# A change to a kernel

A Trainium2 kernel in raw Bass. Each change is traced through the code before it is run; then its result is given, and at the end why.

## The inputs

From the reference program:

~~~python
kernel_name = 'mk_macaron_d1_jaxref_r8_ea3fe9'
_drawn_inputs = setup_inputs
def setup_inputs(seed: int=0):
    np.random.seed(seed)
    _w = jnp.asarray
    def _L0_attn_setup():
        import jax, jax.numpy as jnp
        import numpy as np
        import math
        WINDOW = 64
        N_HEAD = 16
        key = jax.random.key(seed)
        ks = jax.random.split(key, 5)
        B, L, D = (2, 512, 128)
        s = 0.02
        return {'x': jax.random.normal(ks[0], (B, L, D), dtype=jnp.float32), 'Wq': jax.random.normal(ks[1], (D, D), dtype=jnp.float32) * s, 'bq': jnp.zeros((D,), jnp.float32), 'Wk': jax.random.normal(ks[2], (D, D), dtype=jnp.float32) * s, 'bk': jnp.zeros((D,), jnp.float32), 'Wv': jax.random.normal(ks[3], (D, D), dtype=jnp.float32) * s, 'bv': jnp.zeros((D,), jnp.float32), 'Wo': jax.random.normal(ks[4], (D, D), dtype=jnp.float32) * s, 'bo': jnp.zeros((D,), jnp.float32)}
    _L0_attn_in = _L0_attn_setup()
    def _L0_ffn_setup():
        import jax, jax.numpy as jnp
        import numpy as np
        B, L, D = (2, 128, 128)
        HID, E, K = (256, 8, 2)
        key = jax.random.key(seed)
        ks = jax.random.split(key, 4)
        std = 0.02
        return {'x': jax.random.normal(ks[0], (B, L, D), dtype=jnp.float32), 'router_scale': jnp.ones((D,), dtype=jnp.float32), 'router_w': jax.random.normal(ks[1], (D, E), dtype=jnp.float32) * std, 'gating_w': jax.random.normal(ks[2], (E, 2, HID, D), dtype=jnp.float32) * std, 'linear_w': jax.random.normal(ks[3], (E, HID, D), dtype=jnp.float32) * std, 'per_expert_scale': jnp.ones((E,), dtype=jnp.float32)}
    _L0_ffn_in = _L0_ffn_setup()
    _d = {'L0_attn_x': _L0_attn_in['x'], 'L0_attn_Wq': _L0_attn_in['Wq'], 'L0_attn_bq': _L0_attn_in['bq'], 'L0_attn_Wk': _L0_attn_in['Wk'], 'L0_attn_bk': _L0_attn_in['bk'], 'L0_attn_Wv': _L0_attn_in['Wv'], 'L0_attn_bv': _L0_attn_in['bv'], 'L0_attn_Wo': _L0_attn_in['Wo'], 'L0_attn_bo': _L0_attn_in['bo'], 'L0_ffn_router_scale': _L0_ffn_in['router_scale'], 'L0_ffn_router_w': _L0_ffn_in['router_w'], 'L0_ffn_gating_w': _L0_ffn_in['gating_w'], 'L0_ffn_linear_w': _L0_ffn_in['linear_w'], 'L0_ffn_per_expert_scale': _L0_ffn_in['per_expert_scale']}
    _x0 = _d['L0_attn_x']
    _d['L0_attn_x'] = jax.random.normal(jax.random.fold_in(jax.random.key(seed), 1), (16, 256, 128), dtype=_x0.dtype)
    del _x0
    return _d
def setup_inputs(seed=0):
    import zlib
    import numpy as np
    out = dict(_drawn_inputs(seed))
    spreads = {'L0_attn_bq': (0.0, 0.8),
     'L0_attn_bk': (0.0, 0.8),
     'L0_attn_bv': (0.0, 0.381),
     'L0_attn_bo': (0.0, 0.1),
     'L0_ffn_router_scale': (1.0, 0.6),
     'L0_ffn_per_expert_scale': (1.0, 0.6)}
    factors = {'L0_attn_Wq': 8.0,
     'L0_attn_Wk': 8.0,
     'L0_attn_Wv': 8.0,
     'L0_ffn_router_w': 8.0,
     'L0_ffn_gating_w': 8.0,
     'L0_ffn_linear_w': 8.0}
    for name, (base, spread) in spreads.items():
        noise = np.random.default_rng([zlib.crc32(name.encode()), seed]).standard_normal(out[name].shape)
        drawn = base * np.exp(spread * noise) if base else spread * noise
        out[name] = jnp.asarray(drawn.astype(out[name].dtype))
    for name, factor in factors.items():
        out[name] = (out[name] * factor).astype(out[name].dtype)
    return out
~~~

## The kernel

This version passes the check below. Parts that the changes do not touch are left out, as marked.

~~~python
from contextlib import ExitStack
import concourse.bass as bass
from concourse import mybir
F32 = mybir.dt.float32
I32 = mybir.dt.int32
U32 = mybir.dt.uint32
ALU = mybir.AluOpType
ACT = mybir.ActivationFunctionType
AX_X = mybir.AxisListType.X
P = 128
NSEQ, L, D = 16, 256, 128
T = NSEQ * L // P
TG = 4
GROUPS = T // TG
H, DH, W = 16, 8, 64
C = L // W
TS = L // P
ROWS32 = 32
HG = P // ROWS32
# ... lines 20 to 26 stand in the diff
EW = GW + 2 * D
REGION = NSEQ * L + P
RING = 4
XRING = 2 * RING
# ... lines 31 to 36 stand in the diff
BOUNDED = "computed on chip from counts that add up to the tokens"
SCALE = float(DH) ** -0.5
LN_EPS, RMS_EPS = 1e-5, 1e-6
def need(eng, sem, value):
    if not (isinstance(value, int) and value <= 0):
        eng.wait_ge(sem, value)
class Steps:
    def __init__(self, eng, sem):
        self.eng, self.sem, self.base, self.n = eng, sem, 0, 0
# ... lines 46 to 49 left out
    def later(self, ins):
        self.n += 1
        ins.then_inc(self.sem, 1)
    def wait(self):
        self.eng.wait_ge(self.sem, self.base + self.n)
# ... lines 55 to 60 left out
def macaron(nc, x, wq, bq, wk, bk, wv, bv, wo, bo, rscale, rw, experts, pes, consts, picks, out):
    xs = nc.dram_tensor("xs_rows", [ROWS, D + 1], F32, kind="Internal").ap()
    ys = nc.dram_tensor("ys_rows", [TOPK * NSEQ * L + FILLERS * P, D], F32, kind="Internal").ap()
# ... lines 64 to 66 left out
    with ExitStack() as ctx:
        def sb(name, shape, dt=F32):
            return ctx.enter_context(nc.sbuf_tensor(name, shape, dt))
        def sem(name):
            return ctx.enter_context(nc.semaphore(name))
        X = sb("X", [P, T, D])
# ... lines 73 to 85 left out
        IDN, BEFORE, ONES, HMASK, IOTA, REG0, KTH, SIOTA, TRI, SROW, TOKEN, FROW = parts
# ... lines 87 to 97 left out
        NHALF, REPS, EULER = sb("NHALF", [P, T]), sb("REPS", [P, T]), sb("EULER", [P, T])
        FILL = sb("FILL", [P, FILLERS, D + 1])
        ALL, LN, RT = [{m: sb(f"{m}_{which}", [P, n]) for m in ("mean", "var", "vareps", "rstd", "msq", "stok", "shift")}
# ... lines 101 to 103 left out
        XN = sb("XN", [P, TOPK, GROUPS, TG, D + 1])
        XNT = sb("XNT", [P, TG * P])
# ... lines 106 to 109 left out
        DL, EX, WZ = sb("DL", [P, T]), sb("EX", [P, T]), sb("WZ", [P, T])
        OHP, PK = sb("OHP", [P, TOPK, TG, E]), sb("PK", [P, TOPK * T])
        BT = sb("BT", [P, TG + 1, E])
        PX = sb("PX", [P, 2 * TG, E])
        POSM = sb("POSM", [P, TG, E])
        OHD = sb("OHD", [P, TOPK * T, E])
        ROWF = sb("ROWF", [P, TOPK, TG])
        IDX = sb("IDX", [P, GROUPS, TOPK, TG], U32)
        YG = sb("YG", [P, TOPK, TG, D])
# ... lines 119 to 124 stand in the diff
        XST = [sb(f"XST{i}", [P, P]) for i in range(2)]
        GA = [sb(f"GA{i}", [P, HID]) for i in range(2)]
        AV = [sb(f"AV{i}", [P, HID]) for i in range(2)]
        WG = [sb(f"WG{i}", [P, GW]) for i in range(2)]
        YO = sb("YO", [P, XRING, D])
        XA = sb("XA", [P, TG, D])
        XAT = sb("XAT", [P, L])
        PS = ctx.enter_context(nc.psum_tensor("PS", [P, 8, 512], F32))
# ... lines 133 to 138 left out
        ROUTER = [PS[:, 4, :], PS[:, 5, :], PS[:, 6, :]]
        x_loaded = [sem(f"x_loaded{h}") for h in range(PARTS)]
# ... lines 141 to 143 left out
        dve_step, act_step, pool_step = sem("dve_step"), sem("act_step"), sem("pool_step")
        var_ready, rstd_ready, stok_ready = sem("var_ready"), sem("rstd_ready"), sem("stok_ready")
        diff_ready, exp_ready = sem("diff_ready"), sem("exp_ready")
        xn_ready, rt_done, xnt_ready = sem("xn_ready"), sem("rt_done"), sem("xnt_ready")
# ... lines 148 to 154 stand in the diff
        ys_out = [sem(f"ys_out{i}") for i in range(XRING)]
        xt_done, xst_ready, h_done = sem("xt_done"), sem("xst_ready"), sem("h_done")
        gelu_done, av_ready, wg_ready = sem("gelu_done"), sem("av_ready"), sem("wg_ready")
        y_done, yo_ready = sem("y_done"), sem("yo_ready")
# ... lines 159 to 161 left out
        fill_ready, xn2_ready = sem("fill_ready"), sem("xn2_ready")
# ... lines 163 to 173 left out
        stored, groups_sent, tiles_sent = sem("stored"), sem("groups_sent"), sem("tiles_sent")
# ... lines 175 to 192 left out
        def _(sp):
            for h in range(PARTS):
                sp.dma_start(X[:, part_tiles(h), :], x_tiles[:, part_tiles(h), :]).then_inc(x_loaded[h], 16)
            for dst, src in ((CN, consts), (RS, rscale), (RW, rw), (PES, pes), (WQ, wq), (WK, wk), (WV, wv),
                             (BQ, bq), (BK, bk), (BV, bv), (BO, bo)):
                sp.dma_start(dst[:, :], src).then_inc(w_loaded, 16)
            sp.dma_start(WO[:, :], wo).then_inc(w_loaded, 16)
            sp.dma_start(PICKS[:, :], picks).then_inc(picks_loaded, 16)
            sp.dma_start(EXP[:, :], experts).then_inc(e_loaded, 16)
            sp.wait_ge(fill_ready, 1)
            sp.dma_start(xs[E * REGION:ROWS, :].rearrange("(n p) d -> p n d", p=P), FILL[:, E:, :]).then_inc(xs_zeroed, 16)
            def row_at(reg, entry, high):
# ... lines 205 to 234 stand in the diff
                sp.dma_start(VM[W:P, s % 2, 2, :], VM[0:W, s % 2, 1, :]).then_inc(vm_ready[s % 2], 16)
            load_results(0)
            for i in range(-LEAD, T):
                if (g := group(i, 8)) is not None and g + 1 < GROUPS:
                    sp.wait_ge(yg_used, g + 1)
# ... lines 240 to 246 stand in the diff
            with sp.Fori(0, GROUPS - 1) as g:
                sp.wait_ge(combined, (g + 1) * TG)
                sp.dma_start(out_tiles[:, tiles(g), :], X[:, tiles(g), :]).then_inc(stored, 16)
            for h in range(2):
                t = (GROUPS - 1) * TG + h * TG // 2
                sp.wait_ge(combined, t + TG // 2)
                sp.dma_start(out_tiles[:, t:t + TG // 2, :], X[:, t:t + TG // 2, :]).then_inc(stored, 16)
            sp.wait_ge(stored, 16 * (GROUPS + 1))
        @block.gpsimd
        def _(pool):
            pool.memset(FILL[:, :, :], 0.0).then_inc(pool_consts, 1)
# ... lines 258 to 265 left out
            def router_scales(st, at, done):
                rstd, msq, stok, n = st["rstd"][:, at], st["msq"][:, at], st["stok"][:, at], at.stop - at.start
                pool.tensor_tensor(rstd, st["vareps"][:, at], NHALF[:, 0:n], ALU.pow).then_inc(rstd_ready, 1)
                pool.wait_ge(rstd_ready, done + 1)
                step(pool.tensor_tensor(msq, rstd, rstd, ALU.mult))
# ... lines 271 to 298 stand in the diff
            for h in range(PARTS):
# ... lines 300 to 306 stand in the diff
                    t = s * TS + a
                    need(pool, r2_done, t - QRING + 1)
                    for h in range(2):
                        q = QS[:, s % 2, a * P + h * W:a * P + (h + 1) * W]
                        ins = pool.tensor_tensor(QM[:, t % QRING, h, :, :], q.unsqueeze(1).broadcast_to([P, HQ, W]),
# ... lines 312 to 318 left out
            def output_bias(g):
                pool.wait_ge(xa_ready, g + 1)
                pool.wait_ge(bo_ready, 1)
                pool.tensor_tensor(X[:, tiles(g), :], X[:, tiles(g), :],
                                   BO[:, :].unsqueeze(1).broadcast_to([P, TG, D]), ALU.add).then_inc(bo_added, 1)
            def scales_of(g):
                pool.wait_ge(var_ready, PARTS + g + 1)
                router_scales(RT, slice(0, TG), PARTS + g)
            def attend(i):
# ... lines 328 to 332 left out
                    output_bias(g)
                if (g := group(i, -7)) is not None:
                    scales_of(g)
# ... lines 336 to 351 stand in the diff
            offsets = [pe.alloc_register(f"weight_offset{r}") for r in range(RING)]
            def transposes_of_router(k, place, bank):
                pe.wait_ge(xn_ready, TG * (k + 1))
                need(pe, xnt_ready, k)
                for i in range(TG):
                    ins = pe.transpose(bank[:, i * P:(i + 1) * P], XN[:, 0, place, i, 0:D], IDN)
                ins.then_inc(rt_done, 1)
            def logits(k, bank):
                need(pe, lg_used, k)
                pe.wait_ge(xnt_ready, k + 1)
                for i in range(TG):
                    ins = pe.matmul(bank[:, i * E:(i + 1) * E], XNT[:, i * P:(i + 1) * P], RWS[:, :],
                                    start=True, stop=True)
                ins.then_inc(lg_done, 1)
            def prefixes(k, bank):
                need(pe, px_used, k)
                pe.wait_ge(ind_ready, k + 1)
                ind = IND[:, :, :].rearrange("p t e -> p (t e)")
                pe.matmul(bank[:, 0:TG * E], BEFORE, ind, start=True, stop=True)
                pe.matmul(bank[:, TG * E:2 * TG * E], ONES, ind, start=True, stop=True).then_inc(px_done, 1)
            def ffn(ph):
                b = SLOTS * ph
                pe.wait_ge(table_ready, ph + 1)
                def transpose_in(s, r, rounds):
                    pe.wait_ge(xs_in[r], 16 * (rounds + 1 + SLOTS // XRING * ph))
                    pe.transpose(XTP[r % 2], XS[:, r, 0:D], IDN).then_inc(xt_done, 1)
                def load_offset(s, r):
                    pe.load(offsets[r % RING], WOFI[0:1, bass.ds(s, 1)])
                def gates(s, r):
                    pe.wait_ge(xst_ready, b + s + 1)
                    pe.wait_ge(wg_ready, b + s + 1)
                    for c in range(GW // P):
                        ins = pe.matmul(HPS[r % 2][:, c * P:(c + 1) * P], WG[r % 2][:, c * P:(c + 1) * P],
                                        XST[r % 2][:, :], start=True, stop=True)
                    ins.then_inc(h_done, 1)
                def down(s, r):
                    pe.wait_ge(av_ready, b + s + 1)
                    if isinstance(s, int) and s == SLOTS - 1:
                        pe.wait_ge(yo_ready, b + s - 1)
                    o = nc.s_assert_within(pe.snap(offsets[r % RING]), min_val=0, max_val=(E - 1) * EW,
                                           skip_runtime_bounds_check_because=BOUNDED)
                    for c in range(2):
# ... lines 394 to 401 stand in the diff
                    gates(s, r)
                    if not (isinstance(s, int) and s == 0):
                        down(s - 1, (r - 1) % XRING)
                    load_offset(s, r)
# ... lines 406 to 416 stand in the diff
                return slice(a * ROWS32, (a + 1) * ROWS32)
            def window(t, a, v):
                first = max(t % TS * 2 + v // 2 - 1, 0) * W
                return K[strip(a), t // TS % 2, first:first + 2 * W]
# ... lines 421 to 577 left out
            pe.matmul(M1[:, 0:D], BVB[:, :], WO[:, :], start=True, stop=True).then_inc(bvo_done, 1)
# ... lines 579 to 586 left out
            need(pe, px_used, GROUPS)
            pe.wait_ge(bo_ready, 1)
            pe.wait_ge(e_loaded, 16)
# ... lines 590 to 598 stand in the diff
            def router_rows(k, place, bank):
                act.wait_ge(rt_done, k + 1)
                need(act, lg_done, k)
                act.copy(XNT[:, :], bank).then_inc(xnt_ready, 1)
                act.copy(XN[:, 1, place, :, 0:D], XN[:, 0, place, :, 0:D]).then_inc(xn2_ready, 1)
            def ffn(ph):
                b = SLOTS * ph
                def rows(s, r):
                    act.wait_ge(xt_done, b + s + 1)
                    need(act, h_done, b + s - 1)
                    act.copy(XST[r % 2][:, :], XTP[r % 2]).then_inc(xst_ready, 1)
                def gelu(s, r):
                    act.wait_ge(h_done, b + s + 1)
                    need(act, av_ready, b + s - 1)
                    act.activation(GA[r % 2][:, :], HPS[r % 2][:, 0:HID], ACT.Gelu_apprx_tanh).then_inc(gelu_done, 1)
                def step(s, r):
# ... lines 615 to 625 stand in the diff
                    step(s, s % RING)
            def spread_values(s):
                to = VM[:, s % 2, 0:TS, :].rearrange("p a (x c) -> p (a x) c", c=ROWS32)[:, :, 0:DH]
# ... lines 629 to 631 left out
            def stage(i):
                s, odd = i // TS + 1, i % TS
                if odd:
# ... lines 635 to 638 left out
                    if seq(s + 1):
                        act.copy(XAT[:, :], M0[:, L:2 * L]).then_inc(xat_ready, 1)
                elif seq(s):
# ... lines 642 to 645 left out
                    act.activation(K[:, s % 2, :], M0[:, L:2 * L], ACT.Identity, bias=BK[:, :]).then_inc(k_ready, 1)
# ... lines 647 to 653 left out
            def attend(i):
# ... lines 655 to 660 left out
                if moved(i):
# ... lines 662 to 664 left out
                    act.copy(MOP[i % 2][:, :, :].rearrange("p n q -> p (n q)")[:, parts], M0[:, parts]).then_inc(mt_ready, 1)
# ... lines 666 to 677 left out
            with act.Fori(1, GROUPS) as k:
                router_rows(k, k, ROUTER[0])
            ffn(0)
            act.wait_ge(act_step, 2)
# ... lines 682 to 688 stand in the diff
            for g in range(DIRECT, GROUPS):
                act.wait_ge(results_in[g], 16 * TOPK)
                for i in range(TG):
                    act.mul(XN[:, 0, g, i, 0:D], XN[:, 0, g, i, 0:D], CW[:, g * TG + i, 0:1]).then_inc(weighted, 1)
        @block.vector
        def _(dve):
# ... lines 695 to 699 left out
            def moments(st, at, sign=1.0):
                n = at.stop - at.start
                m0, q0, m1, q1 = (BST[:, 0:n, i] for i in (1, 2, 4, 5))
                step.wait()
# ... lines 704 to 712 left out
            def rows_of(k, g, place, st, column):
                for c in range(TOPK):
                    step.later(dve.tensor_scalar(XN[:, c, place, :, D].bitcast(U32), TOKEN[:, tiles(g)],
                                                 float(c * NSEQ * L), None, ALU.add))
                for i in range(TG):
                    normalise(XN[:, 0, place, i, 0:D], g * TG + i, st, column(i)).then_inc(xn_ready, 1)
            def normalise(dst, t, st, a):
                return dve.tensor_scalar(dst, X[:, t, :], st["mean"][:, a], st["rstd"][:, a],
                                         ALU.subtract, ALU.mult)
            def scale_logits(k, stok, bank):
# ... lines 723 to 758 stand in the diff
                step(dve.tensor_scalar(WZ[:, :], EX[:, :], 1.0, None, ALU.add))
                step(dve.reciprocal(WZ[:, :], WZ[:, :]))
                step(dve.scalar_tensor_tensor(out=CW[:, :, 0], in0=PK[:, 0:T], scalar=0.5, in1=WZ[:, :],
                                              op0=ALU.mult, op1=ALU.mult))
# ... lines 763 to 796 stand in the diff
                    dve.wait_ge(gelu_done, b + s + 1)
                    need(dve, y_done, b + s - 1)
                    dve.tensor_tensor(AV[r % 2][:, :], HPS[r % 2][:, HID:GW], GA[r % 2][:, :], ALU.mult)\
                        .then_inc(av_ready, 1)
                def gate_columns(s, r):
                    dve.load(offsets[r % RING], WOFI[0:1, bass.ds(s, 1)])
                    o = nc.s_assert_within(dve.snap(offsets[r % RING]), min_val=0, max_val=(E - 1) * EW,
                                           skip_runtime_bounds_check_because=BOUNDED)
                    dve.tensor_copy(WG[r % 2][:, :], EXP[:, bass.ds(o, GW)]).then_inc(wg_ready, 1)
                def result(s, r, i):
                    dve.wait_ge(y_done, b + s + 1)
                    need(dve, ys_out[r], 16 * (i + SLOTS // XRING * ph))
                    dve.tensor_copy(YO[:, r, :], YPS[r % 2]).then_inc(yo_ready, 1)
                def ffn_round(i):
                    for r in range(XRING):
                        s = i * XRING + r
                        fixed = isinstance(s, int)
                        if not (fixed and s + 1 >= SLOTS):
                            gate(s + 1, r + 1)
# ... lines 816 to 829 stand in the diff
                dve.wait_ge(yg_in, 16 * TOPK * (g + 1))
                for c in range(TOPK):
                    for i in range(TG):
                        last = c == TOPK - 1 and i == TG - 1
                        if i == 0 or last:
                            step.wait()
# ... lines 836 to 840 left out
            def combine_last():
                def first_sums(g):
                    dve.wait_ge(results_in[g], 16 * TOPK)
# ... lines 844 to 860 left out
            def attend(i):
# ... lines 862 to 876 left out
                if blk(i - 2):
# ... lines 878 to 880 left out
                    dve.tensor_tensor(OS[:, :, :], o[:, :, 0:DH], RD[:, :].unsqueeze(2).broadcast_to([P, H, DH]),
                                      ALU.mult).then_inc(os_ready, 1)
                if blk(i - 4):
# ... lines 884 to 886 left out
                    dve.tensor_tensor(X[:, t, :], X[:, t, :], MOP[i % 2][:, 2, :], ALU.add).then_inc(res_done, 1)
                if (g := group(i, 8)) is not None:
                    combine(g)
                if (g := group(i, -7)) is not None:
                    dve.wait_ge(res_done, (g + 1) * TG)
                    row_stats(g, BST)
                    moments(RT, slice(0, TG)).then_inc(var_ready, 1)
                if (g := group(i, -10)) is not None:
# ... lines 895 to 904 stand in the diff
            for b in MB:
                step.later(dve.memset(b[:, :].rearrange("p (a c) -> p a c", c=ROWS32)[:, :, KINDS:KINDS + 1], 1.0))
# ... lines 907 to 912 left out
            def first_rows(k):
                dve.wait_ge(rstd_ready, k * PARTS // GROUPS + 1)
                rows_of(k, k, k, ALL, lambda i: slice(k * TG + i, k * TG + i + 1))
            def first_route(k):
# ... lines 917 to 923 stand in the diff
                rows_in_regions(k, k, k)
            for h in range(PARTS - 1):
                part_stats(h)
            dve.wait_ge(w_loaded, 16 * WEIGHT_LOADS)
            dve.tensor_copy(BVB[:, :], BV[:, :].broadcast_to([P, P])).then_inc(bv_spread, 1)
            step(dve.tensor_copy(BT[:, 0, :], REG0))
            dve.wait_ge(pool_consts, 1)
            dve.tensor_copy(FILL[:, :, D].bitcast(U32), FROW).then_inc(fill_ready, 1)
            dve.tensor_scalar(RWS[:, :], RW[:, :], RS[:, :], float(D) ** -0.5, ALU.mult, ALU.mult).then_inc(consts_set, 1)
            first_rows(0)
            first_rows(1)
            part_stats(PARTS - 1)
            for k in range(GROUPS):
                first_route(k)
# ... lines 938 to 949 stand in the diff
            combine_last()
def kernel(L0_attn_x, L0_attn_Wq, L0_attn_bq, L0_attn_Wk, L0_attn_bk, L0_attn_Wv, L0_attn_bv, L0_attn_Wo,
# ... lines 952 to 960 left out
    part, n_k = np.arange(P), TG * GROUPS + 1
# ... lines 962 to 990 left out
~~~

## The check

Each version is built for the chip and then run in the instruction-level simulator with its race detector on. The run must end, and the outputs must be finite and agree with the reference within bounds. A version can fail by a data race, a semaphore race, a deadlock, NaN or inf, wrong values, a read of memory that it has not written, or a refusal by the build. The simulator fills memory that was never written with NaN and refuses most reads of bytes that still belong to an earlier tile. The race detector takes semaphore waits and drains, with what follows from them, as order. Queue order serves between TensorE's matmuls and transposes, except in the row-tile case below; on another engine it does not order a compute instruction's write after an earlier compute instruction's read, whatever the distance. It also counts as data races, when nothing orders them, two engines on one PSUM bank and 32-partition quadrant, reads included; two matmuls from different row tiles of one tiling mode into one bank and quadrant; and two Pool instructions in which different Q7 cores both read or both write the same 16 partitions, the cores being counted from each operand's start partition. A wait on an engine's compute instruction covers its earlier compute instructions. Most reads of SBUF or PSUM bytes last written under another tensor's name are refused, padding included.

## Change 1, to the kernel above

~~~diff
--- before.py
+++ after.py
@@ -20,7 +20,7 @@
 HQ = H // HG
 KINDS = 4
 QRING = 4
-LEAD, TAIL = 8, 8
+LEAD = 8
 MASKED = -1e9
 E, HID, TOPK = 8, 256, 2
 GW = 2 * HID
@@ -31,6 +31,9 @@
 SLOTS = -(-((NSEQ * L * TOPK + E * (P - 1)) // P) // XRING) * XRING
 SPARE = SLOTS - NSEQ * L * TOPK // P + 1
 ROWS = E * REGION + SPARE * P
+LATE = 2
+EARLY = (TOPK * (GROUPS - LATE) * TG - (E - 1)) // XRING * XRING
+SIDE = T + 4
 FILLERS = E + SPARE
 PARTS = 4
 DIRECT = 2
@@ -119,6 +122,7 @@
         CNT, NT, END = sb("CNT", [P, E]), sb("NT", [P, E]), sb("END", [P, E])
         CMP = sb("CMP", [P, E * (TG * GROUPS + 1)])
         SLT = sb("SLT", [P, SLOTS * E])
+        USED, CHG = sb("USED", [P, E + 1]), sb("CHG", [P, E])
         EID, ST0 = sb("EID", [P, SLOTS]), sb("ST0", [P, SLOTS])
         ROWI, WOFI, TAILI = sb("ROWI", [P, SLOTS], I32), sb("WOFI", [P, SLOTS], I32), sb("TAILI", [P, E], I32)
         XS = sb("XS", [P, XRING, D + 1])
@@ -148,7 +152,7 @@
         lg_done, ind_ready, px_done = sem("lg_done"), sem("ind_ready"), sem("px_done")
         lg_used, px_used = sem("lg_used"), sem("px_used")
         idx_ready = sem("idx_ready")
-        scattered = sem("scattered")
+        scattered, late_scattered = sem("scattered"), sem("late_scattered")
         tails_ready = sem("tails_ready")
         table_ready, tails_zeroed = sem("table_ready"), sem("tails_zeroed")
         xs_in = [sem(f"xs_in{i}") for i in range(XRING)]
@@ -205,30 +209,53 @@
                 sp.load(reg, entry)
                 return nc.s_assert_within(sp.snap(reg), min_val=0, max_val=high, skip_runtime_bounds_check_because=BOUNDED)
             row_regs = [sp.alloc_register(f"row{r}") for r in range(XRING)]
-            def ffn(ph):
-                sp.wait_ge(tails_ready, ph + 1)
+            def load(i, r, ph):
+                need(sp, ys_out[r], 16 * (i + SLOTS // XRING * ph))
+                row = row_at(row_regs[r], ROWI[0:1, bass.ds(i * XRING + r, 1)], ROWS - P)
+                sp.dma_start(XS[:, r, :], xs[bass.ds(row, P), :]).then_inc(xs_in[r], 16)
+            def zero_tail(e):
+                r = row_at(tail_reg, TAILI[0:1, e:e + 1], ROWS - P)
+                sp.dma_start(xs[bass.ds(r, P), :], FILL[:, e, :]).then_inc(tails_zeroed, 16)
+            tail_reg = sp.alloc_register("tail")
+            def results_out(ph):
+                for r in range(XRING):
+                    sp.wait_ge(ys_out[r], 16 * (SLOTS // XRING) * (ph + 1))
+            def first_ffn():
+                sp.wait_ge(tails_ready, 1)
                 for e in range(E):
-                    r = row_at(row_regs[e], TAILI[0:1, e:e + 1], ROWS - P)
-                    sp.dma_start(xs[bass.ds(r, P), :], FILL[:, e, :]).then_inc(tails_zeroed, 16)
-                sp.wait_ge(table_ready, ph + 1)
-                sp.wait_ge(tails_zeroed, 16 * E * (ph + 1))
+                    zero_tail(e)
+                sp.wait_ge(table_ready, 1)
+                sp.wait_ge(tails_zeroed, 16 * E)
                 sp.wait_ge(xs_zeroed, 16)
-                sp.wait_ge(scattered, 16 * TG * TOPK * GROUPS * (ph + 1))
-                def load(i, r):
-                    need(sp, ys_out[r], 16 * (i + SLOTS // XRING * ph))
-                    row = row_at(row_regs[r], ROWI[0:1, bass.ds(i * XRING + r, 1)], ROWS - P)
-                    sp.dma_start(XS[:, r, :], xs[bass.ds(row, P), :]).then_inc(xs_in[r], 16)
+                sp.wait_ge(scattered, 16 * TG * TOPK * GROUPS)
                 for r in range(XRING):
-                    load(0, r)
+                    load(0, r, 0)
                 with sp.Fori(1, SLOTS // XRING) as i:
                     for r in range(XRING):
-                        load(i, r)
-                for r in range(XRING):
-                    sp.wait_ge(ys_out[r], 16 * (SLOTS // XRING) * (ph + 1))
+                        load(i, r, 0)
+                results_out(0)
+            def last_ffn():
+                sp.wait_ge(table_ready, 2)
+                sp.wait_ge(scattered, 16 * TG * TOPK * (2 * GROUPS - LATE))
+                tails_round = EARLY // XRING - 1
+                for i in range(tails_round + 1):
+                    if i == tails_round:
+                        sp.wait_ge(tails_ready, 2)
+                    for r in range(XRING):
+                        load(i, r, 1)
+                        if i == tails_round:
+                            zero_tail(r)
+                sp.wait_ge(table_ready, 3)
+                sp.wait_ge(tails_zeroed, 2 * 16 * E)
+                sp.wait_ge(late_scattered, 16 * TG * TOPK * LATE)
+                with sp.Fori(EARLY // XRING, SLOTS // XRING) as i:
+                    for r in range(XRING):
+                        load(i, r, 1)
+                results_out(1)
             def load_results(g):
                 for c in range(TOPK):
                     sp.dma_start(YG[:, c, :, :], ys_tiles[:, c, tiles(g), :]).then_inc(yg_in, 16)
-            ffn(0)
+            first_ffn()
             def middle_values(s):
                 sp.wait_ge(v_ready, s + 1)
                 sp.dma_start(VM[0:W, s % 2, 2, :], VM[W:P, s % 2, 0, :]).then_inc(vm_ready[s % 2], 16)
@@ -240,7 +267,7 @@
                     load_results(g + 1)
                 if i % TS == 1 and seq(i // TS + 1):
                     middle_values(i // TS + 1)
-            ffn(1)
+            last_ffn()
             for g in range(GROUPS):
                 for c in range(TOPK):
                     sp.dma_start(XN[:, c, g, :, 0:D], ys_tiles[:, c, tiles(g), :]).then_inc(results_in[g], 16)
@@ -271,28 +298,45 @@
                 step(pool.tensor_tensor(msq, msq, st["var"][:, at], ALU.mult))
                 step(pool.tensor_tensor(msq, msq, REPS[:, 0:n], ALU.add))
                 pool.tensor_tensor(stok, msq, NHALF[:, 0:n], ALU.pow).then_inc(stok_ready, 1)
-            def exponentials(ph):
-                pool.wait_ge(diff_ready, GROUPS * (ph + 1))
-                pool.tensor_tensor(EX[:, :], EULER[:, :], DL[:, :], ALU.pow).then_inc(exp_ready, 1)
+            def exponentials(ph, at):
+                pool.wait_ge(diff_ready, GROUPS * ph + at.stop // TG)
+                pool.tensor_tensor(EX[:, at], EULER[:, at], DL[:, at], ALU.pow).then_inc(exp_ready, 1)
             def start_route(k):
                 pool.wait_ge(idx_ready, k + 1)
                 pool.wait_ge(xn2_ready, k + 1)
                 pool.sem_inc(groups_sent, 1)
-            def send_tile(place, i):
+            def send_tile(place, i, done):
                 for c in range(TOPK):
                     pool.indirect_dma_start(xs, bass.IndirectOffsetOnAxis(ap=IDX[:, place, c, i:i + 1], axis=0),
-                                            XN[:, c, place, i, :], None).then_inc(scattered, 16)
+                                            XN[:, c, place, i, :], None).then_inc(done, 16)
             def route(k, place):
                 start_route(k)
                 for i in range(TG):
-                    send_tile(place, i)
+                    send_tile(place, i, scattered)
             def results(ph):
-                with pool.Fori(0, SLOTS // XRING) as i:
+                def send(i, r):
+                    pool.wait_ge(yo_ready, SLOTS * ph + i * XRING + r + 1)
+                    pool.sem_inc(tiles_sent, 1)
+                    pool.indirect_dma_start(ys, bass.IndirectOffsetOnAxis(ap=XS[:, r, D:D + 1].bitcast(U32), axis=0),
+                                            YO[:, r, :], None).then_inc(ys_out[r], 16)
+                fixed = 4 if ph else 0
+                for i in range(fixed):
                     for r in range(XRING):
-                        pool.wait_ge(yo_ready, SLOTS * ph + i * XRING + r + 1)
-                        pool.sem_inc(tiles_sent, 1)
-                        pool.indirect_dma_start(ys, bass.IndirectOffsetOnAxis(ap=XS[:, r, D:D + 1].bitcast(U32), axis=0),
-                                                YO[:, r, :], None).then_inc(ys_out[r], 16)
+                        send(i, r)
+                        late_rows(i * XRING + r)
+                with pool.Fori(fixed, SLOTS // XRING) as i:
+                    for r in range(XRING):
+                        send(i, r)
+            def late_rows(s):
+                g = GROUPS - LATE
+                if s in (1, 3, 5):
+                    send_tile(g, (s + 1) // 2, late_scattered)
+                if s == 8:
+                    exponentials(1, slice((g + 1) * TG, T))
+                if s == 20:
+                    start_route(GROUPS + g + 1)
+                if s in (20, 22, 24, 26):
+                    send_tile(g + 1, s // 2 - 10, late_scattered)
             def part_scales(h):
                 pool.wait_ge(var_ready, h + 1)
                 router_scales(ALL, part_tiles(h), h)
@@ -300,7 +344,7 @@
                 part_scales(h)
             for k in range(GROUPS):
                 route(k, k)
-            exponentials(0)
+            exponentials(0, slice(0, T))
             def mask_queries(s):
                 pool.wait_ge(q_ready, s + 1)
                 for a in range(TS):
@@ -336,16 +380,12 @@
                 g, part = divmod(i - 11, TG)
                 if 0 <= g < GROUPS - 1:
                     if part == 0:
+                        exponentials(1, slice(g * TG, (g + 1) * TG))
                         start_route(GROUPS + g)
-                    send_tile(g, part)
-                elif g == GROUPS - 1 and part == 0:
-                    start_route(GROUPS + g)
-                    for part in range(TG):
-                        send_tile(g, part)
+                    send_tile(g, part, scattered if g < GROUPS - LATE else late_scattered)
             results(0)
-            for i in range(-LEAD, T + TAIL):
+            for i in range(-LEAD, SIDE):
                 attend(i)
-            exponentials(1)
             results(1)
         @block.tensor
         def _(pe):
@@ -394,8 +434,18 @@
                         ins = pe.matmul(YPS[r % 2], AV[r % 2][:, c * P:(c + 1) * P],
                                         EXP[:, bass.ds(o + (GW + c * D), D)], start=(c == 0), stop=(c == 1))
                     ins.then_inc(y_done, 1)
+                def late_routing(s):
+                    k, g = 2 * GROUPS - 1, GROUPS - 1
+                    if s == 2:
+                        transposes_of_router(k, g, ROUTER[0])
+                    if s == 4:
+                        logits(k, ROUTER[1])
+                    if s == 13:
+                        prefixes(k, ROUTER[1][:, L:])
                 def step(i, r):
                     s = i * XRING + r
+                    if ph == 1 and isinstance(s, int):
+                        late_routing(s)
                     last = isinstance(s, int) and s == SLOTS - 1
                     if not last:
                         transpose_in(s + 1, (r + 1) % XRING, i + (r + 1) // XRING)
@@ -406,11 +456,18 @@
                     if last:
                         down(s, r)
                 transpose_in(0, 0, 0)
-                for r in range(XRING):
-                    step(0, r)
-                with pe.Fori(1, SLOTS // XRING - 1) as i:
+                fixed, early = (2, EARLY // XRING) if ph else (1, SLOTS // XRING - 1)
+                for i in range(fixed):
                     for r in range(XRING):
                         step(i, r)
+                with pe.Fori(fixed, early) as i:
+                    for r in range(XRING):
+                        step(i, r)
+                if ph == 1:
+                    pe.wait_ge(table_ready, 3)
+                    with pe.Fori(early, SLOTS // XRING - 1) as i:
+                        for r in range(XRING):
+                            step(i, r)
                 for r in range(XRING):
                     step(SLOTS // XRING - 1, r)
             def strip(a):
@@ -590,9 +647,9 @@
             ffn(0)
             pe.wait_ge(yo_ready, SLOTS)
             pe.wait_ge(picks_loaded, 16)
-            for i in range(-LEAD, T + TAIL):
+            for i in range(-LEAD, SIDE):
                 attend(i)
-            pe.wait_ge(px_used, 2 * GROUPS)
+            pe.wait_ge(px_used, 2 * GROUPS - 1)
             ffn(1)
         @block.scalar
         def _(act):
@@ -615,11 +672,18 @@
                     if not (isinstance(s, int) and s == SLOTS - 1):
                         rows(s + 1, r + 1)
                     gelu(s, r)
+                    if ph == 1 and isinstance(s, int) and s == 2:
+                        act.wait_ge(rt_done, 2 * GROUPS)
+                        act.wait_ge(lg_done, 2 * GROUPS - 1)
+                        act.copy(XNT[:, :], ROUTER[0]).then_inc(xnt_ready, 1)
+                    if ph == 1 and isinstance(s, int) and s == 6:
+                        act.copy(XN[:, 1, GROUPS - 1, :, 0:D], XN[:, 0, GROUPS - 1, :, 0:D]).then_inc(xn2_ready, 1)
                 act.activation(TINY[:, :], BQ[:, :], ACT.Gelu_apprx_tanh).then_inc(act_step, 1)
                 rows(0, 0)
-                for s in range(RING):
-                    step(s, s)
-                with act.Fori(1, SLOTS // RING - 1) as i:
+                fixed = 2 if ph else 1
+                for s in range(fixed * RING):
+                    step(s, s % RING)
+                with act.Fori(fixed, SLOTS // RING - 1) as i:
                     for r in range(RING):
                         step(i * RING + r, r)
                 for s in range(SLOTS - RING, SLOTS):
@@ -682,7 +746,7 @@
             act.activation(TINY[:, :], BQ[:, :], ACT.Exp).then_inc(act_step, 1)
             act.wait_ge(act_step, 3)
             act.wait_ge(vm_zeroed, 2)
-            for i in range(-LEAD, T + TAIL):
+            for i in range(-LEAD, SIDE):
                 attend(i)
             ffn(1)
             act.wait_ge(cw_ready, 1)
@@ -723,36 +787,50 @@
                 dve.wait_ge(lg_done, k + 1)
                 dve.tensor_tensor(LGS[:, :, :], bank[:, 0:TG * E].rearrange("p (t e) -> p t e", e=E),
                                   stok.unsqueeze(2).broadcast_to([P, TG, E]), ALU.mult).then_inc(lg_used, 1)
-            def choose(k, g):
+            def largest(g):
                 for i in range(TG):
                     step.later(dve.max(TOP[:, i, :], LGS[:, i, :]))
+            def which(g):
                 step.wait()
                 dve.tensor_tensor(DL[:, tiles(g)], TOP[:, :, 1], TOP[:, :, 0], ALU.subtract).then_inc(diff_ready, 1)
                 for i in range(TG):
                     step.later(dve.max_index(TIX[:, i, :], TOP[:, i, :], LGS[:, i, :]))
+            def one_hot(g):
                 step.wait()
                 step(dve.tensor_copy(IXF[:, :, :], TIX[:, :, 0:TOPK].rearrange("p t c -> p c t")))
                 for c in range(TOPK):
                     step.later(dve.tensor_tensor(OH[:, c, tiles(g), :], IOTA.unsqueeze(1).broadcast_to([P, TG, E]),
                                                  IXF[:, c, :].unsqueeze(2).broadcast_to([P, TG, E]), ALU.is_equal))
+            def counted(g):
                 step.wait()
                 dve.tensor_tensor(IND[:, :, :], OH[:, 0, tiles(g), :], OH[:, 1, tiles(g), :], ALU.add).then_inc(ind_ready, 1)
+            def choose(g):
+                largest(g)
+                which(g)
+                one_hot(g)
+                counted(g)
             def take_prefixes(k, bank):
                 dve.wait_ge(px_done, k + 1)
                 dve.tensor_copy(PX[:, :, :], bank[:, 0:2 * TG * E].rearrange("p (t e) -> p t e", e=E)).then_inc(px_used, 1)
             def rows_in_regions(k, g, place):
                 dve.wait_ge(px_used, k + 1)
+                add_prefixes()
+                positions(g)
+                row_numbers(place)
+            def add_prefixes():
                 for i in range(TG):
                     step(dve.tensor_tensor(BT[:, i + 1, :], PX[:, TG + i, :], BT[:, i, :], ALU.add))
+            def positions(g):
                 step(dve.tensor_tensor(POSM[:, :, :], PX[:, 0:TG, :], BT[:, 0:TG, :], ALU.add))
                 step.later(dve.tensor_copy(BT[:, 0, :], BT[:, TG, :]))
                 for c in range(TOPK):
                     step.later(dve.tensor_tensor(OHP[:, c, :, :], OH[:, c, tiles(g), :], POSM[:, :, :], ALU.mult))
+            def row_numbers(place):
                 step.wait()
                 step(dve.tensor_reduce(ROWF[:, :, :], OHP[:, :, :, :], AX_X, ALU.add))
                 dve.tensor_scalar(IDX[:, place, :, :], ROWF[:, :, :], 0.0, None, ALU.add).then_inc(idx_ready, 1)
             def weigh(ph):
-                dve.wait_ge(exp_ready, ph + 1)
+                dve.wait_ge(exp_ready, GROUPS * ph + 1)
                 step(dve.tensor_tensor(OHD[:, :, :], OH[:, :, :, :].rearrange("p c t e -> p (c t) e"),
                                        PES[:, :].unsqueeze(1).broadcast_to([P, TOPK * T, E]), ALU.mult))
                 step(dve.tensor_reduce(PK[:, :], OHD[:, :, :], AX_X, ALU.add))
@@ -763,34 +841,108 @@
                 step(dve.tensor_tensor(WZ[:, :], WZ[:, :], EX[:, :], ALU.mult))
                 step(dve.scalar_tensor_tensor(out=CW[:, :, 1], in0=PK[:, T:2 * T], scalar=0.5, in1=WZ[:, :],
                                               op0=ALU.mult, op1=ALU.mult))
-            def table(ph):
-                n = TG * GROUPS + 1
+            def counts():
+                step.wait()
+                step(dve.tensor_tensor(CNT[:, :], BT[:, 0, :], REG0, ALU.subtract))
+            def tails():
                 step.wait()
                 dve.tensor_copy(TAILI[:, :], BT[:, 0, :]).then_inc(tails_ready, 1)
-                step(dve.tensor_tensor(CNT[:, :], BT[:, 0, :], REG0, ALU.subtract))
-                cmp = CMP[:, :].rearrange("p (e k) -> p e k", k=n)
-                step(dve.tensor_tensor(cmp, CNT[:, :].unsqueeze(2).broadcast_to([P, E, n]),
-                                       KTH.rearrange("p (e k) -> p e k", k=n), ALU.is_gt))
+            def tiles_of_experts(whole):
+                n = TG * GROUPS + 1
+                kth = KTH.rearrange("p (e k) -> p e k", k=n)
+                first, than = (1, ALU.is_ge) if whole else (0, ALU.is_gt)
+                cmp = CMP[:, :].rearrange("p (e k) -> p e k", k=n)[:, :, first:n]
+                step(dve.tensor_tensor(cmp, CNT[:, :].unsqueeze(2).broadcast_to([P, E, n - first]), kth[:, :, first:n], than))
                 step(dve.tensor_reduce(NT[:, :], cmp, AX_X, ALU.add))
+            def ends():
                 tri = CMP[:, 0:E * E].rearrange("p (e f) -> p e f", f=E)
                 step(dve.tensor_tensor(tri, NT[:, :].unsqueeze(1).broadcast_to([P, E, E]),
                                        TRI.rearrange("p (e f) -> p e f", f=E), ALU.mult))
                 step(dve.tensor_reduce(END[:, :], tri, AX_X, ALU.add))
-                slt = SLT[:, :].rearrange("p (s e) -> p s e", e=E)
-                step(dve.tensor_tensor(slt, SIOTA.rearrange("p (s e) -> p s e", e=E),
-                                       END[:, :].unsqueeze(1).broadcast_to([P, SLOTS, E]), ALU.is_ge))
-                step(dve.tensor_reduce(EID[:, :], slt, AX_X, ALU.add))
-                step(dve.tensor_tensor(slt, slt, NT[:, :].unsqueeze(1).broadcast_to([P, SLOTS, E]), ALU.mult))
-                step(dve.tensor_reduce(ST0[:, :], slt, AX_X, ALU.add))
-                step(dve.tensor_tensor(ST0[:, :], SROW, ST0[:, :], ALU.subtract))
-                step(dve.tensor_scalar(ST0[:, :], ST0[:, :], float(P), None, ALU.mult))
-                step(dve.scalar_tensor_tensor(out=ST0[:, :], in0=EID[:, :], scalar=float(REGION), in1=ST0[:, :],
+            def slot_view(n):
+                return SLT[:, 0:n * E].rearrange("p (s e) -> p s e", e=E)
+            def experts_of_slots(n):
+                step(dve.tensor_tensor(slot_view(n), SIOTA[:, 0:n * E].rearrange("p (s e) -> p s e", e=E),
+                                       END[:, :].unsqueeze(1).broadcast_to([P, n, E]), ALU.is_ge))
+                step(dve.tensor_reduce(EID[:, 0:n], slot_view(n), AX_X, ALU.add))
+            def first_tiles(n, lengths):
+                step(dve.tensor_tensor(slot_view(n), slot_view(n), lengths.unsqueeze(1).broadcast_to([P, n, E]), ALU.mult))
+                step(dve.tensor_reduce(ST0[:, 0:n], slot_view(n), AX_X, ALU.add))
+                step(dve.tensor_tensor(ST0[:, 0:n], SROW[:, 0:n], ST0[:, 0:n], ALU.subtract))
+            def entries(first, n):
+                step(dve.tensor_scalar(ST0[:, 0:n], ST0[:, 0:n], float(P), None, ALU.mult))
+                step(dve.scalar_tensor_tensor(out=ST0[:, 0:n], in0=EID[:, 0:n], scalar=float(REGION), in1=ST0[:, 0:n],
                                               op0=ALU.mult, op1=ALU.add))
-                step(dve.tensor_copy(ROWI[:, :], ST0[:, :]))
-                step(dve.tensor_scalar(EID[:, :], EID[:, :], float(E - 1), float(EW), ALU.min, ALU.mult))
-                dve.tensor_copy(WOFI[:, :], EID[:, :]).then_inc(table_ready, 1)
-                dve.wait_ge(tails_ready, ph + 1)
+                step.later(dve.tensor_copy(ROWI[:, first:first + n], ST0[:, 0:n]))
+                step(dve.tensor_scalar(EID[:, 0:n], EID[:, 0:n], float(E - 1), float(EW), ALU.min, ALU.mult))
+                dve.tensor_copy(WOFI[:, first:first + n], EID[:, 0:n]).then_inc(table_ready, 1)
+            def table_first():
+                tails()
+                counts()
+                tiles_of_experts(False)
+                ends()
+                experts_of_slots(SLOTS)
+                first_tiles(SLOTS, NT[:, :])
+                entries(0, SLOTS)
+                dve.wait_ge(tails_ready, 1)
                 step(dve.tensor_copy(BT[:, 0, :], REG0))
+            def table_early():
+                counts()
+                tiles_of_experts(True)
+                ends()
+                experts_of_slots(EARLY)
+                first_tiles(EARLY, NT[:, :])
+                entries(0, EARLY)
+                used = USED[:, 0:E]
+                step.later(dve.memset(USED[:, E:E + 1], 0.0))
+                step(dve.tensor_tensor(used, NT[:, :], END[:, :], ALU.subtract))
+                step(dve.tensor_scalar(used, used, float(EARLY), 0.0, ALU.add, ALU.max))
+                step(dve.tensor_tensor(used, used, NT[:, :], ALU.min))
+            def table_rest(s):
+                n = SLOTS - EARLY
+                if s == 20:
+                    counts()
+                if s == 21:
+                    tiles_of_experts(False)
+                if s == 22:
+                    step(dve.tensor_tensor(NT[:, :], NT[:, :], USED[:, 0:E], ALU.subtract))
+                    step(dve.tensor_tensor(CHG[:, :], USED[:, 1:E + 1], USED[:, 0:E], ALU.subtract))
+                if s == 23:
+                    ends()
+                if s == 24:
+                    step(dve.tensor_tensor(CHG[:, :], NT[:, :], CHG[:, :], ALU.subtract))
+                if s == 25:
+                    experts_of_slots(n)
+                if s == 26:
+                    first_tiles(n, CHG[:, :])
+                if s == 27:
+                    step(dve.tensor_tensor(ST0[:, 0:n], ST0[:, 0:n], USED[:, 0:1].broadcast_to([P, n]), ALU.add))
+                if s == 28:
+                    entries(EARLY, n)
+            def late_routing(s):
+                k, g = 2 * GROUPS - 1, GROUPS - 1
+                if s == 5:
+                    scale_logits(k, RT["stok"][:, :], ROUTER[1])
+                if s == 6:
+                    dve.wait_ge(lg_used, k + 1)
+                    largest(g)
+                if s == 7:
+                    which(g)
+                if s == 9:
+                    one_hot(g)
+                if s == 11:
+                    counted(g)
+                if s == 14:
+                    take_prefixes(k, ROUTER[1][:, L:])
+                if s == 15:
+                    dve.wait_ge(px_used, k + 1)
+                    add_prefixes()
+                if s == 17:
+                    positions(g)
+                if s == 18:
+                    row_numbers(g)
+                if s == 19:
+                    tails()
             def ffn(ph):
                 b = SLOTS * ph
                 def gate(s, r):
@@ -816,14 +968,24 @@
                         result(s, r, i)
                         if not (fixed and s + 3 >= SLOTS):
                             gate_columns(s + 3, r + 3)
+                        if fixed and ph == 1:
+                            late_routing(s)
+                            table_rest(s)
                 dve.wait_ge(table_ready, ph + 1)
                 dve.wait_ge(e_loaded, 16)
                 gate_columns(0, 0)
                 gate_columns(1, 1)
+                if ph == 1:
+                    dve.wait_ge(rstd_ready, PARTS + GROUPS)
+                    rows_of(2 * GROUPS - 1, GROUPS - 1, GROUPS - 1, RT, lambda a: slice(a, a + 1))
                 gate(0, 0)
                 gate_columns(2, 2)
-                ffn_round(0)
-                with dve.Fori(1, SLOTS // XRING - 1) as i:
+                fixed = 4 if ph else 1
+                for i in range(fixed):
+                    ffn_round(i)
+                if ph == 1:
+                    dve.wait_ge(table_ready, 3)
+                with dve.Fori(fixed, SLOTS // XRING - 1) as i:
                     ffn_round(i)
                 ffn_round(SLOTS // XRING - 1)
             def combine(g):
@@ -895,10 +1057,12 @@
                     dve.wait_ge(stok_ready, PARTS + g + 1)
                     scale_logits(GROUPS + g, RT["stok"][:, :], M1)
                     dve.wait_ge(lg_used, GROUPS + g + 1)
-                    choose(GROUPS + g, g)
+                    choose(g)
                 if (g := group(i, -11)) is not None:
                     take_prefixes(GROUPS + g, M1)
                     rows_in_regions(GROUPS + g, g, g)
+                if i == SIDE - 2:
+                    table_early()
             for b in MB:
                 step.later(dve.memset(b[:, :], 0.0))
             step.wait()
@@ -917,7 +1081,7 @@
                 dve.wait_ge(stok_ready, k * PARTS // GROUPS + 1)
                 scale_logits(k, ALL["stok"][:, tiles(k)], ROUTER[1])
                 dve.wait_ge(lg_used, k + 1)
-                choose(k, k)
+                choose(k)
                 if k + 2 < GROUPS:
                     first_rows(k + 2)
                 take_prefixes(k, ROUTER[2])
@@ -938,12 +1102,11 @@
                 if k == 0:
                     dve.wait_ge(bvo_done, 1)
                     dve.tensor_tensor(BO[:, :], BO[:, :], M1[:, 0:D], ALU.add).then_inc(bo_ready, 1)
-            table(0)
+            table_first()
             ffn(0)
             weigh(0)
-            for i in range(-LEAD, T + TAIL):
+            for i in range(-LEAD, SIDE):
                 attend(i)
-            table(1)
             ffn(1)
             weigh(1)
             dve.sem_inc(cw_ready, 1)
~~~

### Trace

1. The diff, hunk by hunk.
 - Constants: TAIL goes; LATE=2, EARLY and SIDE=T+4 arrive.
 - Buffers USED and CHG, semaphore `late_scattered`.
 - SP: `ffn` splits into `first_ffn` and `last_ffn`, with XS, ROWI, TAILI and xs; the call sites change.
 - Pool: `exponentials` by slices of EX/DL; `send_tile` takes a semaphore; `results` gains `late_rows`; the attend loop ends at SIDE.
 - PE: `late_routing` at s = 2, 4, 13 in ROUTER[0] and ROUTER[1]; the loops split at EARLY; the px_used wait drops by one.
 - ACT: router copies at s = 2 and 6.
 - DVE: `choose` and `rows_in_regions` split; `weigh` waits for another exp_ready count; the table becomes `table_first`, `table_early` and `table_rest`; `late_routing` enters `ffn_round`; `rows_of` for group 7 enters `ffn(1)`; `table_early` is called at i = SIDE-2.

2. Numbers. T=32, GROUPS=8, XRING=8. SLOTS is ceil(9208/128)=72, which is nine rounds. EARLY is (2*6*4-7)//8*8 = 41//8*8 = 40. SIDE=36, so the attend loops end at i=35. USED and CHG add 68 bytes per partition, which is small.

3. Can the early table name a tile that is not complete? `table_early` runs at the end of DVE's attend(34). `rows_in_regions` for g runs at i=11+4g, so g=5 is at 31 and g=6 at 35; BT[:,0] then counts groups 0 to 5. That is 6144 assignments, 48 tiles' worth, and at most 7 are lost to rounding down over 8 experts, so at least 41 full tiles exist for 40 entries. Late rows land at or beyond each count, outside the full tiles. Closed by `first, than = (1, ALU.is_ge)`.

4. Do the scatter counts agree? `scattered` gets 8 groups in phase 0 and groups 0 to 5 in phase 1: 14 groups, and SP waits 16*8*14. `late_scattered` gets g=6 part 0 at i=35, parts 1 to 3 at s = 1, 3, 5, and g=7 at s = 20, 22, 24, 26: eight tiles, 16 DMAs, against `16 * TG * TOPK * LATE` = 256. Equal.

5. Is there a cycle at slot 40? PE's step 39 transposes slot 40, whose load waits for table_ready 3, tails_zeroed 256 and `late_scattered`. DVE posts the table at s=28 and tails at s=19; Pool sends the last late tile after slot 26. SP's round 4 waits for tails_ready 2, which needs only slots loaded by round 2. Nothing waits back on slot 40, so no cycle is seen.

6. exp_ready: one increment in phase 0, then g = 0 to 6 during attend and the slice 28:32 at s=8, eight more. `weigh(1)` waits for 9. For g the Pool waits diff_ready 8+g+1, posted by DVE's `which(g)`, and DVE ran `weigh(0)` before it, so the EX overwrite follows its read. For the slice at s=8 the wait is 16, posted at DVE s=7. This holds.

7. PE and ACT late routing. Transposes at s=2 wait xn_ready 64, from `rows_of` ahead of `gate(0, 0)`. ACT at s=2 waits rt_done 16 and lg_done 15, then posts xnt_ready 16. PE's logits at s=4 wait for that and write ROUTER[1][:, 0:32], bank 5. Prefixes at s=13 write the same bank from column 256, after ind_ready 16, which DVE posts after its own read of the logits. The FFN's bank names are in left-out lines, so overlap of banks 4 and 5 with XTP, HPS or YPS cannot be settled here.

8. DVE's inputs for group 7. Pool's `scales_of(7)` runs at i=35 and calls `router_scales(RT, slice(0, TG), ...)`. Its first `pow` carries `.then_inc(rstd_ready, 1)`. After it come the two multiplications and the addition on msq, and then the `pow` into `stok` with `.then_inc(stok_ready, 1)`. DVE in `ffn(1)` has `dve.wait_ge(rstd_ready, PARTS + GROUPS)`, value 12, before `rows_of`. That covers RT rstd only; the stok write is a later Pool instruction.

9. Who orders the read of stok? In attend the call has `dve.wait_ge(stok_ready, PARTS + g + 1)` in front of `scale_logits`. For g=7 that iteration would be i=38, which SIDE cuts off. The replacement at s=5 is `scale_logits(k, RT["stok"][:, :], ROUTER[1])`, and the function begins with `dve.wait_ge(lg_done, k + 1)` and then reads `stok`. No wait on stok_ready 12 is printed on this path.

10. Could another chain bring Pool's stok write before DVE's read?
 - lg_done 16 comes from PE logits, from xnt_ready 16 (ACT), from rt_done 16 (PE), from xn_ready 64 (DVE), from rstd_ready 12. The chain ends at the instruction before the msq work.
 - Slot loads: SP waits for `scattered` up to group 5, whose part 3 is sent at i=11+23=34, before Pool enters attend(35).
 - Round 0 loads need ys_out 16*9, phase 0 results only. The first wait on a phase 1 Pool send is the load of slot 8, at 16*10. DVE at s=5 has needed `gate(6)` and `result(5)`; the latter comes from PE's step 6, which transposes slot 7 at most.
 - DVE's own `need(dve, ys_out[r], 16 * (i + 9))` in round 0 is again 144, from phase 0.
 - exp_ready and `late_scattered` are awaited only later.
 So no printed path orders the two. The Trainium skill's overview page states that engines run in parallel and synchronize only through semaphores, so being several slots later gives no order.

11. The Pool write itself: after its rstd wait, four small instructions separate rstd from stok, while DVE has several FFN slots to get through. The value would probably be in place when read, so the numbers may well agree; the race detector works on ordering, not on lateness, and these four fp32 columns are the same bytes under one name.

12. Remaining places, briefly. `start_route(15)` at s=20 waits idx_ready 16 (DVE s=18) and xn2_ready 16 (ACT s=6). `entries(EARLY, n)` writes columns 40 to 71 of ROWI and WOFI while other engines read columns below 40; PE waits `table_ready` 3 before its loop from slot 40, as do SP and DVE before they read there. USED[:, E:E+1] is set by memset before CHG reads it. No second fault emerges.

13. Weighing: the counts, tiles and wait cycles close. The unawaited stok read at DVE s=5 is present on every schedule, since no semaphore path covers it. The forecast is a data race on RT's `stok` between Pool's write and DVE's read; the bank placement left open in step 7 is only a possibility and would fall under the same letter.

Verdict before the run: it fails with a data race (chance of passing: 6 in 100).

### Result

The version failed with a data race.

~~~text
RaceCondition: Single-core race (core 0)
READ(stok_rt) without proper synchronization with prior op WRITE(stok_rt) which is Pool instruction #350, but this READ is only synchronized with Pool instructions through #346.
Prior Instruction I-1778 :  PL TensorTensor wait:S[pool_step]>=47 out=[dt.float32@stok_rt_set:[[4, 128], [1, 4]]] in=[dt.float32@msq_rt_set:[[4, 128], [1, 4]], dt.float32@NHALF_set:[[32, 128], [1, 4]]] op=AluOpType.pow  update:S[stok_ready]++1
Current Instruction I-10314 : DVE TensorTensor wait:S[lg_done]>=16 out=[dt.float32@LGS_set:[[32, 128], [1, 32]]] in=[dt.float32@PS_set+2560:[[4096, 128], [1, 32]], dt.float32@stok_rt_set:[[4, 128], [1, 4], [0, 8]]] op=AluOpType.mult  update:S[lg_used]++1
~~~

## Trying a fix

Steps 8 to 10 found this fault: Pool #350 is the `stok` pow posting `stok_ready`, and DVE's I-10314, waiting only `lg_done` 16, reaches Pool #346. Slot 5 needs `stok_ready` 12, which is `PARTS + GROUPS`, before `scale_logits`. The other printed phase 1 call already waits.

~~~diff
--- before.py
+++ after.py
@@ -923,4 +923,5 @@
                 k, g = 2 * GROUPS - 1, GROUPS - 1
                 if s == 5:
+                    dve.wait_ge(stok_ready, PARTS + GROUPS)
                     scale_logits(k, RT["stok"][:, :], ROUTER[1])
                 if s == 6:
~~~

Four part scales and eight group scales post `stok_ready` twelve times, so the new wait covers the last `pow`. Pool posts it in attend(35), before `results(1)`, and needs no phase 1 slot for it, so no cycle arises. No buffer grows. What remains is a hidden second fault: the FFN's PSUM banks against ROUTER[0] and ROUTER[1], or the late scatters beside the early loads. The printed orders elsewhere close, so passing is more likely. Chance of passing: 77 in 100.

The patched version passed the check.

The passed check confirms that the awaited count lets the phase 1 read of `stok` follow its last write, and that no second fault that the check can see was hidden behind it; the patched version was not run on a chip. The added wait is the order that was missing and no more, so it cures the fault. It gives up no part of the change and only holds DVE at slot 5 until Pool's scales are done. The printed code shows no other place to mend.

## Why change 1 failed

The rule that decides the case comes from the check: a wait on an engine's compute instruction covers that instruction and the engine's earlier compute instructions, never later ones. A wait for an intermediate value of `router_scales` therefore says nothing of its last output.

Before the change the loop ran to T + TAIL = 40, so group 7 was handled at i=38 behind `dve.wait_ge(stok_ready, PARTS + g + 1)`.

The Trainium skill's overview page calls unsynchronized access to one memory a real hazard, so a chip is exposed too; whether it would read stale values depends on timing, and this was not run.

The trace in hindsight. The true cause was reached, and steps 8 to 10 decided it. Step 11 is false in "four small instructions separate rstd from stok": three do (two multiplications and an addition), and stok is the fourth. Step 7 left the bank placement open because the FFN's bank names are left out; the patched version keeps those accesses and passes, which settles that doubt for the checker only. Step 8's "runs at i=35", step 9's i=38 and the attend(35) named with the patch rest on `group`, whose definition is left out. The tile, semaphore and cycle counts in steps 2 to 6 recount correctly. Step 2 reaches the right 72 by another formula than the code's, which takes 9208 // 128 = 71 and rounds it up to a multiple of XRING.

To carry over. When a pipeline's last iteration is cut off and its body is re-issued elsewhere, list each wait the old call site held in front of the call, and check that the new site is ordered, by a wait or by what follows from one, after the instruction that writes each value it reads, and not only after an earlier one of the same helper.
